# A change to a kernel

A Trainium2 kernel in Tile for eight cores. Each change is traced through the code before it is run; then its result is given, and at the end why.

## The inputs

From the reference program:

~~~python
kernel_name = 'mk_conv_preact_d2_conv_nchw384_f32d79'
~~~

The reference program's inputs, by name, type and shape, before any split over the cores:

~~~text
x: bfloat16 [16, 384, 32, 32]
L0_conv_qkv_w: bfloat16 [1152, 384]
L0_conv_proj_w: bfloat16 [384, 384]
L0_conv_proj_b: bfloat16 [384]
L1_conv_weight_coord: bfloat16 [1, 4, 2]
L1_conv_radius: bfloat16 [1, 4, 1, 1]
L1_conv_weights: bfloat16 [1, 384, 4]
~~~

## The kernel

This version passes the check below. Lines that stand in the diff are not repeated here, as marked.

~~~python
import concourse.bass as bass
import concourse.tile as tile
from concourse import mybir
from concourse.libnrt import PhysicalAddress, logical_to_physical_core_id, get_dma_mask_from_physical
BF = mybir.dt.bfloat16
F32 = mybir.dt.float32
I32 = mybir.dt.int32
AF = mybir.ActivationFunctionType
OP = mybir.AluOpType
AX = mybir.AxisListType
ET = mybir.EngineType
SCALE = 32 ** -0.5
EPS = 1e-5
def input_shard_spec():
    return {"x": (("core_a", "core_b", "hbm"), None, None, None)}
def kernel(tc, ins, outs):
    nc = tc.nc
    x = ins["x"]
    out = outs[0]
    qkv_w, proj_w, proj_b = ins["L0_conv_qkv_w"], ins["L0_conv_proj_w"], ins["L0_conv_proj_b"]
    wco, rad, wts = ins["L1_conv_weight_coord"], ins["L1_conv_radius"], ins["L1_conv_weights"]
    groups = [list(range(8))]
    from contextlib import ExitStack
# ... lines 24 to 59 stand in the diff
                                pattern=[[-1, 128]], channel_multiplier=1)
        gav = cp.tile([128, 3, 384], F32, name="gav")
        nc.gpsimd.memset(gav[:], 1.0 / 12.0)
        for kb in range(3):
            v = gav[:, kb, :].rearrange("c (g e) -> c g e", e=12)
            nc.gpsimd.affine_select(out=v, in_=v, compare_op=OP.is_ge, fill=0.0, base=128 * kb,
# ... lines 66 to 94 stand in the diff
                ks = [k for k, o in blocks if o == ob]
                for n, k in enumerate(ks):
# ... lines 97 to 102 stand in the diff
            nc.vector.tensor_mul(var[:], g[:, :, 0:1], g[:, :, 0:1])
            nc.vector.tensor_sub(var[:], g[:, :, 1:2], var[:])
# ... lines 105 to 177 stand in the diff
            ri = cp.tile([128, 1], I32, name="ri")
            nc.vector.tensor_single_scalar(out=ci[:], in_=pi[:], scalar=15, op=OP.bitwise_and)
            nc.vector.tensor_single_scalar(out=ri[:], in_=pi[:], scalar=4, op=OP.logical_shift_right)
            cf = cp.tile([128, 1], F32, name="cf")
            rf = cp.tile([128, 1], F32, name="rf")
            nc.vector.tensor_copy(cf[:], ci[:])
            nc.vector.tensor_copy(rf[:], ri[:])
            wcf = cp.tile([128, 8], F32, name="wcf")
            nc.vector.tensor_copy(wcf[:], wcb[:])
            rr = cp.tile([128, 4], F32, name="rr")
            nc.vector.tensor_copy(rr[:], rdb[:])
            nc.vector.reciprocal(out=rr[:], in_=rr[:])
            dci = cp.tile([128, 2, 21], I32, name="dci")
            nc.gpsimd.iota(dci[:], pattern=[[5, 2], [-1, 21]], base=0, channel_multiplier=0)
            dri = cp.tile([128, 18], I32, name="dri")
            nc.gpsimd.iota(dri[:], pattern=[[-1, 18]], base=5, channel_multiplier=0)
            dc = cp.tile([128, 42], F32, name="dc")
            dr = cp.tile([128, 18], F32, name="dr")
            nc.vector.tensor_copy(dc[:], dci[:].rearrange("p a b -> p (a b)"))
            nc.vector.tensor_copy(dr[:], dri[:])
            nc.vector.tensor_scalar(out=dc[:], in0=dc[:], scalar1=cf[:], scalar2=None, op0=OP.add)
            nc.vector.tensor_scalar(out=dr[:], in0=dr[:], scalar1=rf[:], scalar2=None, op0=OP.add)
            def side(d, n, woff, sgn, name):
                pen = cp.tile([128, n], F32, name=f"pen{name}")
                nc.vector.tensor_mul(pen[:], d[:], d[:])
                nc.vector.tensor_scalar(out=pen[:], in0=pen[:], scalar1=30.0, scalar2=1e30, op0=OP.is_gt, op1=OP.mult)
                a = cp.tile([128, 4, n], F32, name=f"side{name}")
                b = cp.tile([128, 4, n], F32, name=f"sideb{name}")
                for p in range(4):
                    nc.vector.tensor_scalar(out=a[:, p, :], in0=d[:], scalar1=sgn * 0.2, scalar2=wcf[:, 2 * p + woff:2 * p + woff + 1],
                                            op0=OP.mult, op1=OP.add)
                    nc.vector.tensor_scalar(out=b[:, p, :], in0=a[:, p, :], scalar1=-1.0, scalar2=None, op0=OP.mult)
                nc.vector.tensor_max(a[:], a[:], b[:])
                for p in range(4):
                    nc.vector.tensor_add(a[:, p, :], a[:, p, :], pen[:])
                    nc.vector.tensor_scalar(out=a[:, p, :], in0=a[:, p, :], scalar1=rr[:, p:p + 1], scalar2=-1.0,
                                            op0=OP.mult, op1=OP.mult)
                return a
            ca = side(dc, 42, 0, -1.0, "c")
            ra = side(dr, 18, 1, 1.0, "r")
            nc.vector.tensor_scalar(out=ra[:], in0=ra[:], scalar1=1.0, scalar2=None, op0=OP.add)
            for p in range(4):
                tf = wp.tile([128, 2, 18, 21], F32, name="tf")
                for j in range(2):
# ... lines 222 to 233 stand in the diff
            first = True
            seq = []
            for ti in range(4):
                lo, hi = max(8 * ti - 5, 16 * half), min(8 * ti + 13, 16 * half + 16)
                if lo < hi:
# ... lines 239 to 383 stand in the diff
~~~

## The check

Each version is built for the chip and then run in the instruction-level simulator with its race detector on. The run must end, and the outputs must be finite and agree with the reference within bounds. A version can fail by a data race, a semaphore race, a deadlock, NaN or inf, wrong values, a read of memory that it has not written, or a refusal by the build. The simulator fills memory that was never written with NaN and refuses most reads of bytes that still belong to an earlier tile. Tile gives a tile its slot at its first write; tiles of one tag take their slots in the order in which the code first writes them, while other ready work may be reordered; a deadlock over slots is found when the kernel is built. The race detector takes semaphore waits and drains, with what follows from them, as order. Queue order serves between TensorE's matmuls and transposes, except in the row-tile case below; on another engine it does not order a compute instruction's write after an earlier compute instruction's read, whatever the distance. It also counts as data races, when nothing orders them, two engines on one PSUM bank and 32-partition quadrant, reads included; two matmuls from different row tiles of one tiling mode into one bank and quadrant; and two Pool instructions in which different Q7 cores both read or both write the same 16 partitions, the cores being counted from each operand's start partition. A wait on an engine's compute instruction covers its earlier compute instructions. Most reads of SBUF or PSUM bytes last written under another tensor's name are refused, padding included.

## Change 1, to the kernel above

~~~diff
--- before.py
+++ after.py
@@ -24,36 +24,33 @@
     with ExitStack() as es:
         cp = es.enter_context(tc.tile_pool(name="const", bufs=1))
         wp = es.enter_context(tc.tile_pool(name="work", bufs=2))
-        pp = es.enter_context(tc.tile_pool(name="pt", bufs=3))
-        sps = es.enter_context(tc.psum_pool(name="sps", bufs=2))
+        pp = es.enter_context(tc.tile_pool(name="pt", bufs=12))
+        sps = es.enter_context(tc.psum_pool(name="sps", bufs=3))
         aps = es.enter_context(tc.psum_pool(name="aps", bufs=1))
         mps = es.enter_context(tc.psum_pool(name="mps", bufs=1))
+        es.enter_context(tc.manual_schedule(engines={ET.PE, ET.Activation}))
         every = nc.dram_tensor("every_dram", [8, 2, 3, 128, 1024], BF).ap()
         outsb = [cp.tile([128, 3, 1024], BF, name=f"outsb{i}") for i in range(2)]
-        xs = []
-        for i in range(2):
-            xt = cp.tile([128, 3, 1024], BF, name=f"x{i}")
-            xs.append(xt)
+        nc.scalar.preload_act_table_set("natural_log_exp_and_others")
+        xs = [cp.tile([128, 3, 1024], BF, name=f"x{i}") for i in range(2)]
         wq_nat = cp.tile([128, 9, 384], BF, name="wq_nat")
         pj_nat = cp.tile([128, 3, 384], BF, name="pj_nat")
         xv = [x[i].rearrange("(cb c) h w -> c cb (h w)", c=128) for i in range(2)]
+        wqv = qkv_w.rearrange("(ob o) c -> o ob c", o=128)
         for cb in range(3):
             nc.sync.dma_start(out=xs[0][:, cb, :], in_=xv[0][:, cb, :])
-        nc.scalar.dma_start(out=wq_nat[:], in_=qkv_w.rearrange("(ob o) c -> o ob c", o=128))
-        nc.scalar.dma_start(out=pj_nat[:], in_=proj_w.rearrange("(ob o) c -> o ob c", o=128))
+        for ob in (0, 3):
+            nc.sync.dma_start(out=wq_nat[:, ob, :], in_=wqv[:, ob, :])
+        nc.sync.dma_start(out=wq_nat[:, 6:9, :], in_=wqv[:, 6:9, :])
+        nc.sync.dma_start(out=wq_nat[:, 1:3, :], in_=wqv[:, 1:3, :])
+        nc.sync.dma_start(out=wq_nat[:, 4:6, :], in_=wqv[:, 4:6, :])
+        nc.sync.dma_start(out=pj_nat[:], in_=proj_w.rearrange("(ob o) c -> o ob c", o=128))
         nc.sync.dma_start(out=xs[1][:], in_=xv[1])
         pb = cp.tile([128, 3], BF, name="pb")
         wcb = cp.tile([128, 8], BF, name="wcb")
         rdb = cp.tile([128, 4], BF, name="rdb")
         wnat = cp.tile([128, 384, 4], BF, name="wnat")
         wT4 = cp.tile([128, 384], BF, name="wT4")
-        nc.gpsimd.memset(wT4[:], 0.0)
-        with nc.allow_non_contiguous_dma("small"):
-            nc.sync.dma_start(out=pb[:], in_=proj_b.rearrange("(cb c) -> c cb", c=128))
-            nc.sync.dma_start(out=wT4[0:4, :], in_=wts.rearrange("o c p -> (o p) c"))
-        nc.sync.dma_start(out=wcb[:], in_=wco.rearrange("a b c -> (a b c)").partition_broadcast(128))
-        nc.sync.dma_start(out=rdb[:], in_=rad.rearrange("a b c d -> (a b c d)").partition_broadcast(128))
-        nc.sync.dma_start(out=wnat[:], in_=wts.rearrange("a c p -> (a c p)").partition_broadcast(128).rearrange("q (c p) -> q c p", p=4))
         ident = cp.tile([128, 128], BF, name="ident")
         nc.gpsimd.memset(ident[:], 0.0)
         nc.gpsimd.affine_select(out=ident[:], in_=ident[:], compare_op=OP.not_equal, fill=1.0, base=0,
@@ -66,29 +63,50 @@
                                     pattern=[[-12, 32], [0, 12]], channel_multiplier=1)
             nc.gpsimd.affine_select(out=v, in_=v, compare_op=OP.is_ge, fill=0.0, base=11 - 128 * kb,
                                     pattern=[[12, 32], [0, 12]], channel_multiplier=-1)
-        pbf = cp.tile([128, 3], F32, name="pbf")
-        nc.vector.tensor_copy(pbf[:], pb[:])
         vt = [cp.tile([128, 8, 12, 33], BF, name=f"v{i}") for i in range(2)]
         for i in range(2):
             nc.gpsimd.memset(vt[i][:, :, :, 32:33], 1.0)
+        nc.gpsimd.memset(wT4[:], 0.0)
+        with nc.allow_non_contiguous_dma("small"):
+            nc.sync.dma_start(out=pb[:], in_=proj_b.rearrange("(cb c) -> c cb", c=128))
+            nc.sync.dma_start(out=wT4[0:4, :], in_=wts.rearrange("o c p -> (o p) c"))
+        nc.sync.dma_start(out=wcb[:], in_=wco.rearrange("a b c -> (a b c)").partition_broadcast(128))
+        nc.sync.dma_start(out=rdb[:], in_=rad.rearrange("a b c d -> (a b c d)").partition_broadcast(128))
+        nc.sync.dma_start(out=wnat[:], in_=wts.rearrange("a c p -> (a c p)").partition_broadcast(128).rearrange("q (c p) -> q c p", p=4))
+        pbf = cp.tile([128, 3], F32, name="pbf")
+        onesf = cp.tile([128, 128], F32, name="onesf")
+        nc.gpsimd.memset(onesf[:], 1.0)
+        sel = cp.tile([128, 4, 128], BF, name="sel")
+        nc.gpsimd.memset(sel[:], 0.0)
+        for p in range(4):
+            nc.gpsimd.memset(sel[:, p, p:p + 1], 1.0)
+        wrow = cp.tile([128, 4, 384], BF, name="wrow")
+        nc.gpsimd.tensor_copy(wrow[:], wnat[:].rearrange("q c p -> q p c"))
         wT = cp.tile([128, 3, 1152], BF, name="wT")
         pT = cp.tile([128, 3, 384], BF, name="pT")
-        def wtrans(dst, nat, ob):
-            ps = mps.tile([128, 3, 128], BF, name="misc", tag="misc")
+        def misc(shape, dt=F32):
+            return mps.tile(shape, dt, name="misc", tag="misc")
+        def big(shape, dt=F32):
+            return sps.tile(shape, dt, name="s", tag="s")
+        def wtrans(dst, nat, ob, alloc=misc, eng=None):
+            ps = alloc([128, 3, 128], BF)
             for cb in range(3):
                 nc.tensor.transpose(ps[:, cb, :], nat[:, ob, cb * 128:(cb + 1) * 128], ident[:])
-            nc.any.tensor_copy(dst[:, :, ob * 128:(ob + 1) * 128], ps[:])
-        def gn_stats(src, name):
-            st = wp.tile([128, 3, 2, 6], F32, name="bnst")
+            yield 200
+            if eng is nc.scalar:
+                nc.scalar.copy(dst[:, :, ob * 128:(ob + 1) * 128], ps[:])
+            else:
+                nc.vector.tensor_copy(dst[:, :, ob * 128:(ob + 1) * 128], ps[:])
+        def stat_tile(nblk):
+            return wp.tile([128, 3, nblk, 6], F32, name="bnst", tag=f"bnst{nblk}")
+        def gn_finish(st, name, alloc=misc):
             mv = wp.tile([128, 3, 2], F32, name="bnmv")
             for cb in range(3):
-                for h in range(2):
-                    nc.vector.bn_stats(out=st[:, cb, h, :], in_=src[:, cb, h * 512:(h + 1) * 512])
                 nc.vector.bn_aggr(out=mv[:, cb, :], in_=st[:, cb, :, :])
             sq = wp.tile([128, 3, 1], F32, name="bnsq")
             nc.vector.tensor_mul(sq[:], mv[:, :, 0:1], mv[:, :, 0:1])
             nc.vector.tensor_add(mv[:, :, 1:2], mv[:, :, 1:2], sq[:])
-            ps = mps.tile([128, 3, 2], F32, name="misc", tag="misc")
+            ps = alloc([128, 3, 2])
             blocks = [(0, 0), (1, 0), (0, 1), (1, 1), (2, 1), (1, 2), (2, 2)]
             first = True
             for ob in range(3):
@@ -97,6 +115,7 @@
                     nc.tensor.matmul(ps[:, ob, :], lhsT=gav[:, k, ob * 128:(ob + 1) * 128], rhs=mv[:, k, :],
                                      start=first, stop=(ob == 2 and n == len(ks) - 1), skip_group_check=True)
                     first = False
+            yield 400
             g = cp.tile([128, 3, 2], F32, name=f"g_{name}")
             nc.vector.tensor_copy(g[:], ps[:])
             var = wp.tile([128, 3, 1], F32, name="bnvar")
@@ -105,73 +124,104 @@
             nc.vector.tensor_scalar(out=var[:], in0=var[:], scalar1=0.0, scalar2=EPS, op0=OP.max, op1=OP.add)
             nc.scalar.activation(out=var[:], in_=var[:], func=AF.Ln)
             nc.scalar.activation(out=g[:, :, 1:2], in_=var[:], func=AF.Exp, scale=-0.5)
-            return g
-        xn = [cp.tile([128, 3, 1024], BF, name=f"xn{i}") for i in range(2)]
+            gs[name] = g
+        gs = {}
+        xn = [None, None]
         qt = [cp.tile([128, 3, 1024], BF, name=f"q{i}") for i in range(2)]
         kt = [cp.tile([128, 3, 1024], BF, name=f"k{i}") for i in range(2)]
-        def gn1(i):
-            g = gn_stats(xs[i], f"a{i}")
-            for cb in range(3):
-                nc.vector.tensor_scalar(out=xn[i][:, cb, :], in0=xs[i][:, cb, :], scalar1=g[:, cb, 0:1],
-                                        scalar2=g[:, cb, 1:2], op0=OP.subtract, op1=OP.mult)
-        def qk_unit(i, dst, ob, off, h):
-            ps = mps.tile([128, 512], F32, name="misc", tag="misc")
+        def gn1(i, alloc=misc):
+            st = stat_tile(2)
+            for cb in range(3):
+                for h in range(2):
+                    nc.vector.bn_stats(out=st[:, cb, h, :], in_=xs[i][:, cb, h * 512:(h + 1) * 512])
+            yield from gn_finish(st, f"a{i}", alloc)
+            g = gs[f"a{i}"]
+            xn[i] = wp.tile([128, 3, 1024], BF, name="xn", tag="xn", bufs=1)
+            for h in range(2):
+                for cb in range(3):
+                    nc.vector.tensor_scalar(out=xn[i][:, cb, h * 512:(h + 1) * 512], in0=xs[i][:, cb, h * 512:(h + 1) * 512],
+                                            scalar1=g[:, cb, 0:1], scalar2=g[:, cb, 1:2], op0=OP.subtract, op1=OP.mult)
+        def qk_unit(i, dst, ob, off, h, alloc=misc, eng=None):
+            ps = alloc([128, 512])
             for cb in range(3):
                 nc.tensor.matmul(ps[:], lhsT=wT[:, cb, off + ob * 128: off + (ob + 1) * 128],
                                  rhs=xn[i][:, cb, h * 512:(h + 1) * 512], start=(cb == 0), stop=(cb == 2))
-            nc.vector.tensor_copy(dst[:, ob, h * 512:(h + 1) * 512], ps[:])
+                yield 263
+            if eng is nc.scalar:
+                nc.scalar.copy(dst[:, ob, h * 512:(h + 1) * 512], ps[:])
+            else:
+                nc.vector.tensor_copy(dst[:, ob, h * 512:(h + 1) * 512], ps[:])
         def v_unit(i, mb):
-            ps = mps.tile([128, 384], F32, name="misc", tag="misc")
+            ps = misc([128, 384])
             for cb in range(3):
                 nc.tensor.matmul(ps[:], lhsT=xn[i][:, cb, mb * 128:(mb + 1) * 128], rhs=wT[:, cb, 768:1152],
                                  start=(cb == 0), stop=(cb == 2))
+            yield 600
             nc.vector.tensor_copy(vt[i][:, mb, :, 0:32], ps[:].rearrange("m (h d) -> m h d", d=32))
-        atok = [cp.tile([128, 8, 384], BF, name=f"atok{i}") for i in range(2)]
-        aT = [cp.tile([128, 3, 1024], BF, name=f"aT{i}") for i in range(2)]
-        rec = [cp.tile([128, 2, 4, 12], F32, name=f"rec{i}") for i in range(2)]
-        def qk_mm(i, t, h, mb):
-            s = sps.tile([128, 3, 512], F32, name="s", tag="s")
-            for j in range(3):
-                hd = 3 * t + j
-                ob, r = hd // 4, 32 * (hd % 4)
-                nc.tensor.matmul(s[:, j, :], lhsT=kt[i][r:r + 32, ob, mb * 128:(mb + 1) * 128],
-                                 rhs=qt[i][r:r + 32, ob, h * 512:(h + 1) * 512], start=True, stop=True)
-            return s
-        def av_mm(i, t, h, mb, p, acc):
-            for j in range(3):
-                for nb in range(4):
-                    nc.tensor.matmul(acc[:, nb, j, :], lhsT=p[:, j, nb * 128:(nb + 1) * 128],
-                                     rhs=vt[i][:, mb, 3 * t + j, :], start=(mb == 0 and j == 0 and nb == 0),
-                                     stop=(mb == 7 and j == 2 and nb == 3), skip_group_check=True)
-        def av_fin(i, t, h, acc):
-            r = rec[i][:, h, t, :].rearrange("p (a b) -> p a b", b=3)
+        rec = [cp.tile([128, 4, 3, 2, 4], F32, name=f"rec{i}") for i in range(2)]
+        def qk_mm(i, nq, ob, mp):
+            s2 = [sps.tile([128, 4, 256], F32, name="s", tag="s") for _ in range(2)]
+            for ph in range(2):
+                for s, h in ((0, ph), (0, 2 + ph), (1, 1 - ph), (1, 3 - ph)):
+                    mb = 2 * mp + s
+                    nc.tensor.matmul(s2[s][:, h, :], lhsT=kt[i][32 * h:32 * h + 32, ob, mb * 128:(mb + 1) * 128],
+                                     rhs=qt[i][32 * h:32 * h + 32, ob, nq * 256:(nq + 1) * 256], start=True, stop=True)
+            return s2
+        def av_mm(i, nq, ob, mp, p2, acc):
+            for s in range(2):
+                mb = 2 * mp + s
+                for j in range(4):
+                    for nb in range(2):
+                        nc.tensor.matmul(acc[:, nb, j, :], lhsT=p2[s][:, j, nb * 128:(nb + 1) * 128],
+                                         rhs=vt[i][:, mb, 4 * ob + j, :], start=(mb == 0 and j == 0 and nb == 0),
+                                         stop=(mb == 7 and j == 3 and nb == 1), skip_group_check=True)
+        atoks = {}
+        def av_fin(i, nq, ob, acc):
+            if ob == 0:
+                atoks[(i, nq)] = wp.tile([128, 2, 384], BF, name="atok", tag="atok")
+            atok = atoks[(i, nq)]
+            r = rec[i][:, nq, ob]
             nc.vector.reciprocal(out=r, in_=acc[:, :, :, 32])
             nc.vector.tensor_tensor(
-                out=atok[i][:, h * 4:(h + 1) * 4, t * 96:(t + 1) * 96].rearrange("p a (b d) -> p a b d", d=32),
-                in0=acc[:, :, :, 0:32], in1=r.unsqueeze(3).to_broadcast([128, 4, 3, 32]), op=OP.mult)
-        def at_unit(i, h, cb):
-            ps = mps.tile([128, 512], BF, name="misc", tag="misc")
-            for nb in range(4):
-                nc.tensor.transpose(ps[:, nb * 128:(nb + 1) * 128], atok[i][:, h * 4 + nb, cb * 128:(cb + 1) * 128], ident[:])
-            nc.vector.tensor_copy(aT[i][:, cb, h * 512:(h + 1) * 512], ps[:])
+                out=atok[:, :, ob * 128:(ob + 1) * 128].rearrange("p a (b d) -> p a b d", d=32),
+                in0=acc[:, :, :, 0:32], in1=r.unsqueeze(3).to_broadcast([128, 2, 4, 32]), op=OP.mult)
+        aTs, x1ps = {}, {}
+        def at_unit(i, nq):
+            atok = atoks[(i, nq)]
+            ps = misc([128, 3, 256], BF)
+            for cb in range(3):
+                for nb in range(2):
+                    nc.tensor.transpose(ps[:, cb, nb * 128:(nb + 1) * 128], atok[:, nb, cb * 128:(cb + 1) * 128], ident[:])
+            yield 450
+            aTs[(i, nq)] = wp.tile([128, 3, 256], BF, name="aT", tag="aT")
+            nc.vector.tensor_copy(aTs[(i, nq)][:], ps[:])
         x1 = [cp.tile([128, 3, 1024], BF, name=f"x1_{i}") for i in range(2)]
-        x1p = [cp.tile([128, 3, 1024], BF, name=f"x1p_{i}") for i in range(2)]
-        def proj_unit(i, h, ob):
-            ps = mps.tile([128, 512], F32, name="misc", tag="misc")
-            for kb in range(3):
-                nc.tensor.matmul(ps[:], lhsT=pT[:, kb, ob * 128:(ob + 1) * 128], rhs=aT[i][:, kb, h * 512:(h + 1) * 512],
-                                 start=(kb == 0), stop=(kb == 2))
-            nc.vector.scalar_tensor_tensor(out=x1[i][:, ob, h * 512:(h + 1) * 512], in0=ps[:], scalar=pbf[:, ob:ob + 1],
-                                           in1=xs[i][:, ob, h * 512:(h + 1) * 512], op0=OP.add, op1=OP.add)
-            for ti in (2 * h, 2 * h + 1):
-                nc.vector.tensor_copy(
-                    x1p[i][:, ob, ti * 256:(ti + 1) * 256].rearrange("c (t r w) -> c t r w", t=2, w=16),
-                    x1[i][:, ob, ti * 256:(ti + 1) * 256].rearrange("c (r t w) -> c t r w", t=2, w=16))
+        st2 = {}
+        def proj_unit(i, nq, obs, alloc=misc):
+            aT = aTs[(i, nq)]
+            if nq == 0 and obs[0] == 0:
+                st2[i] = wp.tile([128, 3, 4, 6], F32, name="st2", tag="st2")
+            if obs[0] == 0:
+                x1ps[(i, nq)] = wp.tile([128, 3, 256], BF, name="x1p", tag="x1p")
+            x1p = x1ps[(i, nq)]
+            ps = alloc([128, len(obs), 256])
+            sl = slice(nq * 256, (nq + 1) * 256)
+            for n, ob in enumerate(obs):
+                for kb in range(3):
+                    nc.tensor.matmul(ps[:, n, :], lhsT=pT[:, kb, ob * 128:(ob + 1) * 128], rhs=aT[:, kb, :],
+                                     start=(kb == 0), stop=(kb == 2))
+                yield 400
+            for n, ob in enumerate(obs):
+                nc.vector.scalar_tensor_tensor(out=x1[i][:, ob, sl], in0=ps[:, n, :], scalar=pbf[:, ob:ob + 1],
+                                               in1=xs[i][:, ob, sl], op0=OP.add, op1=OP.add)
+                nc.gpsimd.tensor_copy(x1p[:, ob, :].rearrange("c (t r w) -> c t r w", t=2, w=16),
+                                      x1[i][:, ob, sl].rearrange("c (r t w) -> c t r w", t=2, w=16))
+                nc.vector.bn_stats(out=st2[i][:, ob, nq, :], in_=x1[i][:, ob, sl])
         xp = cp.tile([128, 8, 4, 384], BF, name="xp")
-        wrow = cp.tile([128, 4, 384], BF, name="wrow")
-        nc.gpsimd.tensor_copy(wrow[:], wnat[:].rearrange("q c p -> q p c"))
         tz = cp.tile([128, 4, 2, 18, 21], BF, name="tz")
         def build_toeplitz():
+            yield 0
+            nc.vector.tensor_copy(pbf[:], pb[:])
             pi = cp.tile([128, 1], I32, name="pi")
             nc.gpsimd.iota(pi[:], pattern=[[0, 1]], base=0, channel_multiplier=1)
             ci = cp.tile([128, 1], I32, name="ci")
@@ -222,12 +272,18 @@
                     nc.gpsimd.tensor_add(tf[:, j], ra[:, p, :].unsqueeze(2).to_broadcast([128, 18, 21]),
                                          ca[:, p, j * 21:(j + 1) * 21].unsqueeze(1).to_broadcast([128, 18, 21]))
                 nc.gpsimd.tensor_scalar(out=tz[:, p], in0=tf[:], scalar1=0.0, scalar2=None, op0=OP.max)
-        def xt_unit(i, tl):
+        def xt_unit(i, tl, tail=False):
             ti, tj = tl // 2, tl % 2
-            ps = mps.tile([128, 384], BF, name="misc", tag="misc")
-            for cb in range(3):
-                nc.tensor.transpose(ps[:, cb * 128:(cb + 1) * 128], x1p[i][:, cb, tl * 128:(tl + 1) * 128], ident[:])
-            nc.vector.tensor_tensor(out=xp[:, tl], in0=ps[:].unsqueeze(1).to_broadcast([128, 4, 384]),
+            x1p = x1ps[(i, ti)]
+            ps = misc([128, 384], BF)
+            for cb in range(3):
+                nc.tensor.transpose(ps[:, cb * 128:(cb + 1) * 128], x1p[:, cb, tj * 128:(tj + 1) * 128], ident[:])
+            yield 220
+            src = ps
+            if tail:
+                src = wp.tile([128, 384], BF, name="xr", tag="xr")
+                nc.scalar.copy(src[:], ps[:])
+            nc.vector.tensor_tensor(out=xp[:, tl], in0=src[:].unsqueeze(1).to_broadcast([128, 4, 384]),
                                     in1=wrow[:], op=OP.mult)
         def conv_mms(ps, half, lhs, final):
             o = ps.rearrange("c (r w) -> c r w", w=32)
@@ -239,145 +295,232 @@
                     for tj in range(2):
                         for p in range(4):
                             seq.append((ti, tj, p, lo, hi))
+            cost = 0
             for n, (ti, tj, p, lo, hi) in enumerate(seq):
                 c0 = 11 * tj
                 nc.tensor.matmul(o[:, lo - 16 * half:hi - 16 * half, c0:c0 + 21], lhsT=lhs(ti * 2 + tj, p),
                                  rhs=tz[:, p, tj, lo - (8 * ti - 5):hi - (8 * ti - 5), :],
                                  start=first, stop=(final and n == len(seq) - 1), skip_group_check=True)
                 first = False
+                cost += max(30, (hi - lo) * 21 * 0.513)
+                if cost > 300:
+                    yield cost
+                    cost = 0
+            yield cost
         esum = cp.tile([128, 1024], BF, name="esum")
-        sel = cp.tile([128, 4, 128], BF, name="sel")
-        nc.gpsimd.memset(sel[:], 0.0)
-        for p in range(4):
-            nc.gpsimd.memset(sel[:, p, p:p + 1], 1.0)
+        ecn = cp.tile([128, 3, 512], BF, name="ecn")
         def esum_unit(half):
-            ps = mps.tile([128, 512], F32, name="misc", tag="misc")
-            conv_mms(ps[:], half, lambda tl, p: sel[:, p, :], True)
+            ps = misc([128, 512])
+            yield from conv_mms(ps[:], half, lambda tl, p: sel[:, p, :], True)
             nc.vector.tensor_copy(esum[:, half * 512:(half + 1) * 512], ps[:])
+        def ecn_unit(cb):
+            ps = misc([128, 512])
+            nc.tensor.matmul(ps[:], lhsT=wT4[:, cb * 128:(cb + 1) * 128], rhs=esum[:, 0:512], start=True, stop=True)
+            yield 263
+            nc.vector.tensor_copy(ecn[:, cb, :], ps[:])
         mw = [cp.tile([128, 384], BF, name=f"mw{i}") for i in range(2)]
-        def gn2(i):
-            g = gn_stats(x1[i], f"b{i}")
-            return g
-        def mw_unit(i, g):
+        def mw_unit(i, alloc=misc):
+            g = gs[f"b{i}"]
             gm = wp.tile([128, 3, 128], F32, name="gm")
             for cb in range(3):
                 nc.vector.tensor_scalar(out=gm[:, cb, :], in0=ident[:], scalar1=g[:, cb, 0:1], scalar2=-1.0, op0=OP.mult, op1=OP.mult)
-            ps = mps.tile([128, 384], F32, name="misc", tag="misc")
+            ps = alloc([128, 384])
             nc.tensor.matmul(ps[:], lhsT=onesf[:], rhs=gm[:].rearrange("a b c -> a (b c)"), start=True, stop=True)
+            yield 800
             nc.vector.tensor_tensor(out=mw[i][:], in0=ps[:], in1=wT4[:], op=OP.mult)
-        onesf = cp.tile([128, 128], F32, name="onesf")
-        nc.gpsimd.memset(onesf[:], 1.0)
-        def conv_unit(i, g, cb, half):
-            ps = mps.tile([128, 512], F32, name="misc", tag="misc")
-            conv_mms(ps[:], half, lambda tl, p: xp[:, tl, p, cb * 128:(cb + 1) * 128], False)
-            nc.tensor.matmul(ps[:], lhsT=mw[i][:, cb * 128:(cb + 1) * 128], rhs=esum[:, half * 512:(half + 1) * 512],
+        def conv_unit(i, cb, half, alloc=misc):
+            ps = alloc([128, 512])
+            yield from conv_mms(ps[:], half, lambda tl, p: xp[:, tl, p, cb * 128:(cb + 1) * 128], False)
+            g = gs[f"b{i}"]
+            sl = slice(half * 512, (half + 1) * 512)
+            nc.tensor.matmul(ps[:], lhsT=mw[i][:, cb * 128:(cb + 1) * 128], rhs=esum[:, sl],
                              start=False, stop=True, skip_group_check=True)
-            nc.vector.scalar_tensor_tensor(out=outsb[i][:, cb, half * 512:(half + 1) * 512], in0=ps[:], scalar=g[:, cb, 1:2],
-                                           in1=x1[i][:, cb, half * 512:(half + 1) * 512], op0=OP.mult, op1=OP.add)
-        ocol = es.enter_context(tc.collective(replica_groups=groups, shared_outs=[every], sems=4))
-        outv = out.rearrange("b (cb c) h w -> b c cb (h w)", c=128)
-        def send_unit(i, cbs, k):
+            yield 263
+            nc.vector.scalar_tensor_tensor(out=outsb[i][:, cb, sl], in0=ps[:], scalar=g[:, cb, 1:2],
+                                           in1=x1[i][:, cb, sl], op0=OP.mult, op1=OP.add)
+        cv0 = cp.tile([128, 3, 512], F32, name="cv0")
+        def conv_early(cb):
+            ps = misc([128, 512])
+            yield from conv_mms(ps[:], 0, lambda tl, p: xp[:, tl, p, cb * 128:(cb + 1) * 128], True)
+            nc.vector.tensor_copy(cv0[:, cb, :], ps[:])
+        def late_rows(i, cb, nm):
+            g = gs[f"b{i}"]
+            u = wp.tile([128, 512], F32, name="u0", tag="u0")
+            nc.vector.scalar_tensor_tensor(out=u[:], in0=ecn[:, cb, :], scalar=nm[:, cb, 0:1], in1=cv0[:, cb, :],
+                                           op0=OP.mult, op1=OP.add)
+            nc.vector.scalar_tensor_tensor(out=outsb[i][:, cb, 0:512], in0=u[:], scalar=g[:, cb, 1:2],
+                                           in1=x1[i][:, cb, 0:512], op0=OP.mult, op1=OP.add)
+        ocol = es.enter_context(tc.collective(replica_groups=groups, shared_outs=[every], sems=8))
+        outv = out.rearrange("(q i) (cb c) h w -> i cb c q (h w)", i=2, c=128)
+        def send_unit(i, cbs, p0, p1, k):
             sem = ocol.sems[k]
             for arm in tc.SwitchCoreId([ET.Pool, ET.SP], n=128):
                 r = arm.logical % 8
+                dst = lambda q, cb: every[q, i, cb, :, p0:p1]
                 if r == 0:
                     total = 0
                     root = arm.pa.phys
                     for q in range(1, 8):
                         total += bin(get_dma_mask_from_physical(
                             logical_to_physical_core_id(arm.logical + q, arm.node_id_4), root)).count("1")
-                    ocol.wait_entry_barrier(synchronizes=[every[:, i, cbs[0]:cbs[-1] + 1]])
-                    ocol.wait_inc(sem, total, acquire=[every[:, i, cbs[0]:cbs[-1] + 1]])
-                    for q in range(8):
-                        srct = outsb[i][:, cbs[0]:cbs[-1] + 1, :] if q == 0 else every[q, i, cbs[0]:cbs[-1] + 1].rearrange("cb c f -> c cb f")
-                        nc.sync.dma_start(out=outv[2 * q + i][:, cbs[0]:cbs[-1] + 1, :], in_=srct)
+                    acq = [every[:, i, cbs[0]:cbs[-1] + 1, :, p0:p1]]
+                    ocol.wait_entry_barrier(synchronizes=acq)
+                    ocol.wait_inc(sem, total, acquire=acq)
+                    for cb in cbs:
+                        nc.sync.dma_start(out=outv[i, cb, :, 0, p0:p1], in_=outsb[i][:, cb, p0:p1])
+                        for q in range(1, 8):
+                            nc.sync.dma_start(out=outv[i, cb, :, q, p0:p1], in_=dst(q, cb))
                 else:
                     root = logical_to_physical_core_id(arm.logical - r, arm.node_id_4)
                     pa = PhysicalAddress.from_phys(root, node_id=arm.node_id_4)
                     mask = get_dma_mask_from_physical(arm.pa.phys, root)
-                    ocol.remote_dma(every[r, i, cbs[0]:cbs[-1] + 1].rearrange("cb c f -> c cb f"), outsb[i][:, cbs[0]:cbs[-1] + 1, :],
+                    ocol.remote_dma(every[r, i, cbs[0]:cbs[-1] + 1, :, p0:p1].rearrange("cb c f -> c cb f"),
+                                    outsb[i][:, cbs[0]:cbs[-1] + 1, p0:p1],
                                     remote_sem=sem, pid=pa.pnc, routing_id=pa.rid, dma_engine_mask=mask)
-        for ob in (0, 3, 6, 7, 8, 1, 4, 2, 5):
-            wtrans(wT, wq_nat, ob)
-        gn1(0)
-        qk_unit(0, qt[0], 0, 0, 0)
-        qk_unit(0, kt[0], 0, 384, 0)
-        qk_unit(0, kt[0], 0, 384, 1)
+        def run(gen):
+            for _ in gen:
+                pass
+        run(wtrans(wT, wq_nat, 0, big, nc.scalar))
+        run(wtrans(wT, wq_nat, 3, big, nc.scalar))
+        run(gn1(0))
+        run(qk_unit(0, qt[0], 0, 0, 0, big))
+        run(qk_unit(0, kt[0], 0, 384, 0, big, nc.scalar))
         from collections import deque
         fill = deque()
-        gs = {}
-        for mb in range(8):
-            fill.append(lambda mb=mb: v_unit(0, mb))
-        for ob in (1, 2):
-            for h in range(2):
-                if h == 0:
-                    fill.append(lambda ob=ob: qk_unit(0, qt[0], ob, 0, 0))
-                fill.append(lambda ob=ob, h=h: qk_unit(0, kt[0], ob, 384, h))
+        done = set()
+        cur = [None]
+        def add(name, gen):
+            fill.append((name, gen))
+        def step():
+            while cur[0] is not None or fill:
+                if cur[0] is None:
+                    cur[0] = fill.popleft()
+                name, gen = cur[0]
+                try:
+                    return next(gen)
+                except StopIteration:
+                    done.add(name)
+                    cur[0] = None
+            return None
+        def ensure(name):
+            while name not in done:
+                if step() is None:
+                    raise AssertionError(name)
+        debt = [0.0]
+        def pump(budget):
+            debt[0] += budget
+            while debt[0] > 0:
+                c = step()
+                if c is None:
+                    debt[0] = 0
+                    return
+                debt[0] -= c
+        def lazy(f, *a):
+            def g():
+                yield from f(*a)
+            return g()
+        def call(f):
+            f()
+            return
+            yield
+        def qkv(i, part):
+            if part == 0:
+                add(("k", i, 0, 1), qk_unit(i, kt[i], 0, 384, 1))
+            if part == 1:
+                for ob in (1, 2):
+                    add(("wt", ob), wtrans(wT, wq_nat, ob))
+                    add(("wt", 3 + ob), wtrans(wT, wq_nat, 3 + ob))
+                    add(("q", i, ob, 0), qk_unit(i, qt[i], ob, 0, 0))
+                    add(("k", i, ob, 0), qk_unit(i, kt[i], ob, 384, 0))
+                    add(("k", i, ob, 1), qk_unit(i, kt[i], ob, 384, 1))
+                    if ob == 1:
+                        for vb in (6, 7, 8):
+                            add(("wt", vb), wtrans(wT, wq_nat, vb))
+                        for mb in range(8):
+                            add(("v", i, mb), v_unit(i, mb))
+                for ob in range(3):
+                    add(("q", i, ob, 1), qk_unit(i, qt[i], ob, 0, 1))
+        done.update({("q", 0, 0, 0), ("k", 0, 0, 0)})
+        qkv(0, 0)
+        qkv(0, 1)
         for ob in range(3):
-            fill.append(lambda ob=ob: qk_unit(0, qt[0], ob, 0, 1))
-        fill.append(lambda: gn1(1))
-        for ob in range(3):
-            fill.append(lambda ob=ob: wtrans(pT, pj_nat, ob))
-        fill.append(build_toeplitz)
+            add(("pt", ob), wtrans(pT, pj_nat, ob))
+        add("toep", lazy(build_toeplitz))
+        add("gn1b", lazy(gn1, 1))
         for ob in range(3):
             for h in range(2):
-                fill.append(lambda ob=ob, h=h: qk_unit(1, qt[1], ob, 0, h))
-                fill.append(lambda ob=ob, h=h: qk_unit(1, kt[1], ob, 384, h))
+                add(("q", 1, ob, h), lazy(qk_unit, 1, qt[1], ob, 0, h))
+                add(("k", 1, ob, h), lazy(qk_unit, 1, kt[1], ob, 384, h))
         for mb in range(8):
-            fill.append(lambda mb=mb: v_unit(1, mb))
+            add(("v", 1, mb), lazy(v_unit, 1, mb))
+        late = []
         for h in range(2):
-            fill.append(lambda h=h: esum_unit(h))
-        def post_half(i, h):
-            r = []
-            for cb in range(3):
-                r.append(lambda cb=cb: at_unit(i, h, cb))
-            for ob in range(3):
-                r.append(lambda ob=ob: proj_unit(i, h, ob))
-            return r
-        def post_img(i):
-            r = []
-            for tl in range(8):
-                r.append(lambda tl=tl: xt_unit(i, tl))
-            def st():
-                gs[i] = gn2(i)
-            r.append(st)
-            r.append(lambda: mw_unit(i, gs[i]))
-            for cb in range(3):
-                for h in range(2):
-                    r.append(lambda cb=cb, h=h: conv_unit(i, gs[i], cb, h))
-                if i == 1:
-                    r.append(lambda cb=cb: send_unit(1, [cb], 1 + cb))
-            if i == 0:
-                r.append(lambda: send_unit(0, [0, 1, 2], 0))
-            return r
-        for _ in range(17):
-            fill.popleft()()
-        its = [(i, h, t, mb) for i in range(2) for h in range(2) for t in range(4) for mb in range(8)]
+            late.append((("es", h), lazy(esum_unit, h)))
+        for cb in range(3):
+            late.append((("ec", cb), lazy(ecn_unit, cb)))
+        def post_quarter(i, nq):
+            tail = i == 1 and nq == 3
+            add(("at", i, nq), lazy(at_unit, i, nq))
+            add(("pj", i, nq, 0), lazy(proj_unit, i, nq, (0, 1)))
+            add(("pj", i, nq, 1), lazy(proj_unit, i, nq, (2,)))
+            for tl in (2 * nq, 2 * nq + 1):
+                add(("xt", i, tl), lazy(xt_unit, i, tl, tail))
+            if i == 0 and nq == 1:
+                for n, g in late:
+                    add(n, g)
+            if i == 0 and nq == 3:
+                add("gn2a", lazy(lambda: gn_finish(st2[0], "b0")))
+                add("mwa", lazy(mw_unit, 0))
+                for cb in range(3):
+                    for h in range(2):
+                        add(("cv", 0, cb, h), lazy(conv_unit, 0, cb, h))
+                add("senda", call(lambda: send_unit(0, [0, 1, 2], 0, 1024, 0)))
+            if i == 1 and nq == 2:
+                for cb in range(3):
+                    add(("ce", cb), lazy(conv_early, cb))
+        pairs = [(i, nq, ob, mp) for i in range(2) for nq in range(4) for ob in range(3) for mp in range(4)]
         pend = []
         accs = {}
         def flush():
-            i, h, t, mb, p = pend.pop(0)
-            if mb == 0:
-                accs[0] = aps.tile([128, 4, 3, 33], F32, name="acc", tag="acc")
-            av_mm(i, t, h, mb, p, accs[0])
-            if mb == 7:
-                av_fin(i, t, h, accs[0])
-                if t == 3:
-                    fill.extend(post_half(i, h))
-                    if h == 1:
-                        fill.extend(post_img(i))
-        cnt = 0
-        for (i, h, t, mb) in its:
-            s = qk_mm(i, t, h, mb)
-            p = pp.tile([128, 3, 512], BF, name="p", tag="p")
-            nc.scalar.activation(out=p[:], in_=s[:], func=AF.Exp, scale=SCALE)
-            if len(pend) >= 1:
+            i, nq, ob, mp, p2 = pend.pop(0)
+            for mb in (2 * mp, 2 * mp + 1):
+                ensure(("v", i, mb))
+            if mp == 0:
+                accs[0] = aps.tile([128, 2, 4, 33], F32, name="acc", tag="acc")
+            av_mm(i, nq, ob, mp, p2, accs[0])
+            if mp == 3:
+                av_fin(i, nq, ob, accs[0])
+                if ob == 2:
+                    post_quarter(i, nq)
+        for u, (i, nq, ob, mp) in enumerate(pairs):
+            ensure(("q", i, ob, nq // 2))
+            ensure(("k", i, ob, mp // 2))
+            s2 = qk_mm(i, nq, ob, mp)
+            p2 = []
+            for s in range(2):
+                p = pp.tile([128, 4, 256], BF, name="p", tag="p")
+                nc.scalar.activation(out=p[:], in_=s2[s][:], func=AF.Exp, scale=SCALE)
+                p2.append(p)
+            pump(430 if u >= 5 else 600)
+            pend.append((i, nq, ob, mp, p2))
+            lag = 5 if u < 6 else 1
+            nfl = 0
+            while len(pend) > lag and nfl < 2:
                 flush()
-            pend.append((i, h, t, mb, p))
-            cnt += 1
-            if fill and (cnt <= 12 or cnt % 2 == 0):
-                fill.popleft()()
+                nfl += 1
+            pump(430 if u >= 5 else 600)
         while pend:
             flush()
-        while fill:
-            fill.popleft()()
+        while step() is not None:
+            pass
+        run(gn_finish(st2[1], "b1"))
+        g = gs["b1"]
+        nm = cp.tile([128, 3, 1], F32, name="nm")
+        nc.vector.tensor_scalar(out=nm[:], in0=g[:, :, 0:1], scalar1=-1.0, scalar2=None, op0=OP.mult)
+        for cb in range(3):
+            late_rows(1, cb, nm)
+            send_unit(1, [cb], 0, 512, 1 + cb)
+        run(mw_unit(1))
+        for cb in range(3):
+            run(conv_unit(1, cb, 1, big))
+            send_unit(1, [cb], 512, 1024, 4 + cb)
~~~

### Trace

1. The hunks in order.
- Pools: `pt` 3→12 bufs, `sps` 2→3; PE and Activation go to `manual_schedule`; loads are re-split.
- Setup: `onesf`, `sel`, `wrow` move up. `wtrans` and the GroupNorm helpers become generators, with `alloc=misc` or `big`.
- Attention: score tiles change from `[128, 3, 512]` to two `[128, 4, 256]` per step; `acc` becomes `[128, 2, 4, 33]`; `atok`, `aT`, `x1p`, `xn` become tagged `wp` tiles.
- `xt_unit` gains a tail copy through `xr`; `conv_mms` yields.
- New `ecn`, `cv0`, `late_rows`; sends go to 8 semaphores with column ranges.
- The driver becomes `pump`/`ensure` over a FIFO `fill`.

2. PSUM space. A score tile is 4·256·4 = 4096 B, two banks; three bufs give 6. `acc` is 264·4 = 1056 B, one bank. `misc` is at most 2048 B (`[128, 512]` F32), one bank. The sum is 8 of 8, which fits. `big([128, 512])` takes a two-bank slot.

3. SBUF. `pt` goes from 3·3072 = 9216 B to 12·2048 = 24576 B. `cv0` (6 KiB), `ecn` (3 KiB), `u0` (2·2 KiB) and smaller tiles are added. The two-image `atok`, `aT`, `x1p` (12 KiB each) shrink to 3 KiB each, and `xn` goes from 12 to 6 KiB. The net growth is small.

4. Can the `atok` slots deadlock, with PE now in code order? `atok` has 2 bufs. The third, (0,2), is first written in `av_fin` for pair 27, flushed at u=28. Its slot needs the reads of `at_unit(0, 0)`, queued behind the initial fill. That fill costs 14090 for image 0, 600 for `pT`, 400 for `gn1`, 9468 + 4800 for image 1: 29358. At u=28, after the first pump, pumped work is 5·1200 + 23·860 + 430 = 26210, and the earlier `ensure` calls add 2378 (600 + 200 at `v`, 789 + 789 at u=8). That is 28588, so `at_unit(0, 0)` is not yet issued. It comes in the first pump of u=29 (29448 > 29358). Between the two, PE has only `v_unit(1, 7)` and `qk_mm` of pair 29; neither needs `acc` or `atok`. The next `av_mm`, which does wait for `av_fin`, comes after that pump. DVE is not in the manual set, so its copy out of `misc` may pass the stalled `av_fin`. The wait resolves.

5. Later quarters. `atok` (0,3) is first written at u=40, with `at_unit(0, 1)` at about 31448 against some 38900 pumped. (1,2) is first written at u=76; the image-0 conv backlog, about 20900 from u=48, is gone near u=73. `aT` and `x1p` are written and read in FIFO order. `xn` has one buf, but `gn1b` follows every image-0 `qk_unit` and `v_unit`. No cycle over slots appears.

6. Accumulation flags. In `proj_unit`, `start` at n=1 clears the bank's bits after the n=0 group has ended, and the data stay. `acc` uses `start` only on its first matmul. `conv_early` ends its own group and is copied to `cv0`; `late_rows` adds the mean term from `ecn` in SBUF. All of these are full-row matmuls, so queue order serves.

7. Now the score matmuls:
`for s, h in ((0, ph), (0, 2 + ph), (1, 1 - ph), (1, 3 - ph)):`
writing `s2[s][:, h, :]` from `kt[i][32 * h:32 * h + 32, ...]`. The row tile is therefore 32h, with K=32 and all 128 output columns. A slice is 256·4 = 1024 B, so in tile s, h=0 and h=1 share its first bank and h=2 and h=3 its second.

8. By hand for pair 0, with A0, A1 the banks of `s2[0]` and B0, B1 those of `s2[1]`.
- ph=0: row 0→A0, row 64→A1, row 32→B0, row 96→B1. Four row tiles, four banks.
- ph=1: row 32→A0, row 96→A1, row 0→B0, row 64→B1.

So A0 is written by row tile 0 and then by row tile 32, on all four quadrants. The old tile gave each head 512 fp32, a whole bank, so its row tiles never shared one.

9. Does the ph split order the two writes of A0? The ph=1 matmul on row 32 follows the ph=0 matmul on row 32 into B0, through their common row tile. That earlier one is not ordered after row 0→A0, being itself on another row tile. The chain from row 0→A0 leads along row tile 0 only to row 0→B0. It never reaches row 32→A0.

10. Does a semaphore close it? Both writes go to one tile within one `qk_mm`, with no DVE or Activation access between. The waits PE has there come from slot reuse: B0 may wait for the Activation read of the tile formerly in its slot. Such a wait covers earlier Activation work and what that waited on, not the row 0→A0 matmul just issued. No drain or manual dependency stands in the lines. The framework leaves two TensorE writes to one tile, with no other engine's access between, in queue order alone. The Trainium skill's PSUM page states that different row tiles may not access one bank at the same time, and that software must synchronise them; it reports error 1004 at 4 or more fp32 columns per matmul, and here there are 256. The TensorE page states that matmuls end in program order, but its overlapped tiles start a few ns apart, so that does not separate the accesses. The check excepts row tiles from queue order.

11. How often: every pair repeats it in four banks (A0, A1, B0, B1), for u=0 through u=95, whatever the order on the other engines.

12. Remaining places. The sends use semaphores 0, 1..3 and 4..6 of 8, and any two of them differ in image, `cbs` or column range, so each acquire covers its own bytes. The `x1p` copy on Pool has SBUF operands only. `xr` is written by ScalarE under its own name before the multiply. `pbf` is filled in `build_toeplitz`, ahead of the first `proj_unit` in the FIFO. `gs["b0"]` is set before `mw_unit(0)` runs. Nothing here fails earlier.

13. Weighing. The slot timing of step 4 is tight but closes, and space fits exactly. The shared bank between row tiles 0 and 32 (and 64 and 96) occurs on every schedule from the first pair of score matmuls, with no wait between. The forecast is a data race reported on the score PSUM banks.

Verdict before the run: it fails with a data race (chance of passing: 14 in 100).

### Result

The version failed with a data race.

~~~text
concourse.bass_interp.WorkerRaceCondition: Worker process crashed during simulation: 1 (exit code 1), 2 (exit code 1), 3 (exit code 1), 4 (exit code 1), 5 (exit code 1), 6 (exit code 1), 7 (exit code 1), 8 (exit code 1)
Worker 1 raised bass_rust.PsumBankConflict: PSUM bank conflict (core 0): PE WRITE(s_247) and the earlier PE WRITE(s_247) both use PSUM bank 4, partitions 0-31, and nothing orders them: the earlier instruction is PE instruction #33 and engine PE is only synchronized with PE instructions through #31. PSUM collision: two Tensor Engine matmuls from different row tiles (stationary operands at SBUF partitions 0 and 32, tiling mode 32x128) write the same PSUM bank quadrant (partitions 0-127 and 0-127) without ordering. The PE array runs different row tiles of one tiling mode concurrently; on trn2 thi [cut]
Prior Instruction I-249 :  PE Matmult wait:S[DVE_88]>=35 out=[dt.float32@s_247_set:[[1024, 128], [1, 256]]] in=[dt.bfloat16@q0_172_set:[[3072, 32], [1, 256]], dt.bfloat16@k0_174_set:[[3072, 32], [1, 128]]] start_tensor_calc=True stop_tensor_calc=True tile_size=(32, 128) tile_position=(0, 0) ldweights=False  layer=timed_kernel
Current Instruction I-253 :  PE Matmult out=[dt.float32@s_247_set+256:[[1024, 128], [1, 256]]] in=[dt.bfloat16@q0_172_set+98304:[[3072, 32], [1, 256]], dt.bfloat16@k0_174_set+98304:[[3072, 32], [1, 128]]] start_tensor_calc=True stop_tensor_calc=True tile_size=(32, 128) tile_position=(32, 0) ldweights=False  layer=timed_kernel
Prior Instruction Traceback:
File "kernel.py", line 498, in kernel
s2 = qk_mm(i, nq, ob, mp)
File "kernel.py", line 167, in qk_mm
nc.tensor.matmul(s2[s][:, h, :], lhsT=kt[i][32 * h:32 * h + 32, ob, mb * 128:(mb + 1) * 128],
~~~

## Trying a fix

Steps 7 to 10 found this. In `s_247`, I-249 (PE #33, row tile 0, offset 0) and I-253 (row tile 32, offset +256) write bank 4, while PE is synchronized only through #31. Each bank must receive one head only, so the slices need regrouping by head.

~~~diff
--- before.py
+++ after.py
@@ -165,5 +165,5 @@
                 for s, h in ((0, ph), (0, 2 + ph), (1, 1 - ph), (1, 3 - ph)):
                     mb = 2 * mp + s
-                    nc.tensor.matmul(s2[s][:, h, :], lhsT=kt[i][32 * h:32 * h + 32, ob, mb * 128:(mb + 1) * 128],
+                    nc.tensor.matmul(s2[h // 2][:, 2 * (h % 2) + s, :], lhsT=kt[i][32 * h:32 * h + 32, ob, mb * 128:(mb + 1) * 128],
                                      rhs=qt[i][32 * h:32 * h + 32, ob, nq * 256:(nq + 1) * 256], start=True, stop=True)
             return s2
@@ -173,5 +173,5 @@
                 for j in range(4):
                     for nb in range(2):
-                        nc.tensor.matmul(acc[:, nb, j, :], lhsT=p2[s][:, j, nb * 128:(nb + 1) * 128],
+                        nc.tensor.matmul(acc[:, nb, j, :], lhsT=p2[j // 2][:, 2 * (j % 2) + s, nb * 128:(nb + 1) * 128],
                                          rhs=vt[i][:, mb, 4 * ob + j, :], start=(mb == 0 and j == 0 and nb == 0),
                                          stop=(mb == 7 and j == 3 and nb == 1), skip_group_check=True)
~~~

Each score bank now holds both key blocks of one head, so within a pair only row tile 32h writes it, in queue order. A reused slot waits for the Activation read, which followed the old matmuls. `av_mm` uses the same index map, and shapes, buffer counts and the eight-bank total stay. The early race may have hidden another in the sends or the tail, but the build already accepted the slot schedule, so passing is likely. Chance of passing: 84 in 100.

The patched version passed the check.

The run confirms that the regrouping by head removes the conflict; the patched version was not run on a chip. The patch cures the fault, adds no wait, and keeps the issue order, tile sizes and pools. "Each bank must receive one head only" is too strong: a semaphore wait between the two row tiles would also order them. "A reused slot waits for the Activation read" misses one `big` tile of the setup, which `nc.vector` reads.

## Why change 1 failed

The deciding rule stands in the check, the Trainium skill's PSUM page and the message: queue order does not separate row tiles of one tiling mode. Before the change `s[:, j, :]` held 512 fp32, a whole bank per head, so within one score tile no wait between row tiles was needed.

A chip is exposed too: the skill page measured error 1004 at 4 or more fp32 columns per matmul. Whether these two matmuls overlap on a chip is not run.

The trace in hindsight. The forecast before the first run was right. Steps 7 to 10 decided it, and they hold.

Step 2's figures recount: 6 + 1 + 1 = 8 banks. Step 3 is false in "The net growth is small": by its own figures `pt`, `cv0`, `ecn` and `u0` add 15 + 6 + 3 + 4 = 28 KiB, while `atok`, `aT`, `x1p` and `xn` give back 27 + 6 = 33 KiB, and the smaller tiles (`xr`, 1.5 KiB, is the largest) do not make up the difference, so the total shrinks; nothing turned on it. Step 1's "sends go to 8 semaphores" is loose: 8 are allocated and the sends use 0 to 6, as step 12 says. Step 4's sums also recount: 14090 + 600 + 400 + 9468 + 4800 = 29358, and 26210 + 2378 = 28588.

Steps 4 and 5 leaned on an inferred schedule for their slot claims. A deadlock over slots is found when the kernel is built, and change 1 already reached the simulation; the patched version keeps the pools and the driver and ended, so no slot deadlock exists. The same pass bears out the claims of steps 6 and 12 as far as the simulator goes.

To carry over. When a change moves or narrows matmul outputs in PSUM, recount which of them share a 2 KiB bank and a 32-partition quadrant; if they come from different row tiles of one tiling mode, queue order on TensorE does not separate their writes, and they need separate banks or quadrants, one row tile, or a semaphore wait or an explicit drain between them.
